# A change to a kernel

A Trainium2 kernel in raw Bass. Each change is traced through the code before it is run; then its result is given, and at the end why.

## The inputs

From the reference program:

~~~python
kernel_name = 'mk_flamingo_gated_d2_seqx_r8_1b7cf7'
~~~

The reference program's inputs, by name, type and shape:

~~~text
x: float32 [16, 128, 256]
ctx_2048: float32 [16, 128, 256]
mask_SxS2_bc0: bool [128, 128]
mask_BxS2_bk0: bool [16, 128]
g_xattn: float32 [2]
g_ffn: float32 [2]
L0_xattn_Wq: float32 [256, 256]
L0_xattn_bq: float32 [256]
L0_xattn_Wk: float32 [64, 256]
L0_xattn_bk: float32 [64]
L0_xattn_Wv: float32 [64, 256]
L0_xattn_bv: float32 [64]
L0_xattn_Wo: float32 [256, 256]
L0_xattn_bo: float32 [256]
L0_ffn_w_up: float32 [512, 256]
L0_ffn_w_down: float32 [256, 512]
L1_xattn_ln_w: float32 [256]
L1_xattn_ln_b: float32 [256]
L1_xattn_wq: float32 [2048, 256]
L1_xattn_wq_scale: float32 []
L1_xattn_q_in_scale: float32 [256]
L1_xattn_wqx: float32 [2048, 256]
L1_xattn_wqx_scale: float32 []
L1_xattn_qx_in_scale: float32 [256]
L1_xattn_wk: float32 [1024, 256]
L1_xattn_wk_scale: float32 []
L1_xattn_k_in_scale: float32 [256]
L1_xattn_wv: float32 [1024, 256]
L1_xattn_wv_scale: float32 []
L1_xattn_v_in_scale: float32 [256]
L1_xattn_w_kv_x: float32 [2048, 256]
L1_xattn_qln_w: float32 [128]
L1_xattn_qln_b: float32 [128]
L1_xattn_kln_w: float32 [128]
L1_xattn_kln_b: float32 [128]
L1_xattn_qxln_w: float32 [128]
L1_xattn_qxln_b: float32 [128]
L1_xattn_kxln_w: float32 [128]
L1_xattn_kxln_b: float32 [128]
L1_xattn_wproj: float32 [256, 4096]
L1_xattn_proj_w_scale: float32 []
L1_xattn_proj_in_scale: float32 []
L1_xattn_proj_smooth: float32 [4096]
L1_ffn_Wr: float32 [8, 256]
L1_ffn_Win: float32 [8, 512, 256]
L1_ffn_Wout: float32 [8, 256, 512]
~~~

## The kernel

This version passes the check below. Parts that the changes do not touch are left out, as marked.

~~~python
from contextlib import ExitStack
import numpy as np
import concourse.bass as bass
from concourse import mybir
from concourse.alu_op_type import AluOpType as ALU
ACT = mybir.ActivationFunctionType
AX = mybir.AxisListType.X
F32 = mybir.dt.float32
F16 = mybir.dt.float16
BF16 = mybir.dt.bfloat16
U16 = mybir.dt.uint16
U8 = mybir.dt.uint8
U32 = mybir.dt.uint32
I32 = mybir.dt.int32
P = 128
B = 16
D = 256
KD = D // P
# ... lines 19 to 22 left out
SLOT = 2 * D + 4
# ... lines 24 to 27 left out
        self.sem, self.per, self.lead = nc.alloc_semaphore(name), per, lead
    def prime(self, engine):
        engine.sem_inc(self.sem, self.per * self.lead)
    def at(self, i, k=None):
        return (i + self.lead) * self.per + (self.per if k is None else k)
class Chain:
    def __init__(self, nc, name, per):
        self.sem, self.per, self.name = nc.alloc_semaphore(name), per, name
    def start(self, engine, i):
        self.engine, self.i, self.n = engine, i, 0
    def link(self, instruction):
        instruction.then_inc(self.sem, 1)
        self.n += 1
        self.engine.wait_ge(self.sem, self.i * self.per + self.n)
    def end(self):
        assert self.n == self.per, f"chain {self.name}: {self.n} links"
class Pieces:
    def __init__(self, nc):
        self.nc, self.flags, self.pieces = nc, {}, {}
    def flag(self, name, owner, per=1, lead=1):
# ... lines 48 to 50 left out
    def piece(self, name, engine):
        def keep(f):
            self.pieces[(name, engine)] = f
            return f
        return keep
    def run(self, block, before, body, after, loop):
        for owner, hook in (("tensor", block.tensor), ("vector", block.vector), ("scalar", block.scalar),
                            ("gpsimd", block.gpsimd), ("sync", block.sync)):
            self.program(owner, hook, before, body, after, loop)
    def run_pipelined(self, block, orders, count, ahead, behind):
        def at(owner, i):
            return [(name, i + shift, *item) for name, shift, *item in orders(owner)]
# ... lines 63 to 87 left out
        name, _, item = word.partition(":")
# ... lines 89 to 94 left out
def prepare_common(nc, a):
# ... lines 96 to 106 left out
    t["blank"] = nc.alloc_sbuf_tensor("blank_slot", [P, SLOT], F16)
    t["slots"] = nc.dram_tensor("slots", [SLOTS, SLOT], F16, kind="Internal").ap()
    t["picked"] = nc.dram_tensor("picked", [2 * B * P, D], F32, kind="Internal").ap()
    number = nc.alloc_sbuf_tensor("token_number", [P, B], I32)
    loaded, made, cast, gated = (nc.alloc_semaphore(n) for n in ("common_loaded", "ident_made", "common_cast", "gates_made"))
    with nc.Block() as block:
        @block.sync
        def _(e):
            for q in range(4):
                e.dma_start(t["x"][:, 4 * q:4 * q + 4, :],
                            a["x"][4 * q:4 * q + 4].rearrange("b p d -> p b d")).then_inc(loaded, 16)
        @block.gpsimd
        def _(e):
# ... lines 120 to 130 left out
            e.iota(number[:, :], pattern=[[P, B]], base=0, channel_multiplier=1).then_inc(made, 1)
            e.memset(t["blank"][:, 0:2 * D], 0.0)
            e.memset(t["blank"][:, :].bitcast(F32)[:, D:D + 1], NOWHERE)
            e.memset(t["blank"][:, :].bitcast(F32)[:, D + 1:D + 2], 0.0).then_inc(made, 1)
# ... lines 135 to 138 left out
        def _(e):
            for n, g in enumerate((a["g_xattn"], a["g_ffn"])):
                e.dma_start(t["gates"][:, 2 * n:2 * n + 2],
                            g.unsqueeze(0).to_broadcast([P, 2])).then_inc(loaded, 16)
# ... lines 143 to 168 left out
def layer0(nc, a, t, ctx):
# ... lines 170 to 188 left out
    psum = [ctx.enter_context(nc.psum_tensor(f"ps0_{n}", [P, 512], F32)) for n in range(8)]
# ... lines 190 to 195 left out
    with nc.Block() as block:
        @block.sync
        def _(e):
            e.dma_start(bq[:, :], a["bq"]).then_inc(early, 16)
            e.dma_start(bo[:, :], a["bo"].unsqueeze(0).to_broadcast([P, D])).then_inc(early, 16)
            e.dma_start(wq[:, :, :], a["WqT"].rearrange("(k p) n -> p k n", p=P)).then_inc(early, 16)
            e.dma_start(causal8[:, :], a["causal"]).then_inc(early, 16)
            e.dma_start(pad8[:, :, :], a["padding"].unsqueeze(0).to_broadcast([P, B, P])).then_inc(early, 16)
# ... lines 204 to 207 left out
            e.dma_start(bv[:, :], a["bv"].unsqueeze(0).to_broadcast([P, G0 * HD0])).then_inc(wdone, 16)
# ... lines 209 to 234 left out
    def _(e, i):
        e.wait_ge(summed, 1)
        e.matmul(F1[:, 0:2], t["ones"][:, :], steps[:, 0, :], start=True, stop=True).then_inc(summed, 1)
    @s.piece("made", "tensor")
    def _(e, i):
        e.wait_ge(summed, 3)
        e.wait_ge(late, 16 * 7)
    @s.piece("late", "vector")
    def _(e, i):
        chain = Chain(nc, "w0_chain", 10)
# ... lines 245 to 263 left out
    S = psum[1:5]
    O = psum[5]
    stats = sb("stats_p", [P, 6])
    mv = sb("mv_p", [P, 2])
    spare = sb("spare", [P, 1])
    rstd = sb("rstd_p", [P, 1])
# ... lines 270 to 299 left out
    sig = s.flag
# ... lines 301 to 323 left out
    def _(e, i):
        c_p1.start(e, i)
        c_p1.link(e.bn_stats(stats[:, :], x[:, i, :]))
        e.memset(spare[:, :], 0.0)
        e.bn_aggr(mv[:, :], stats[:, :]).then_inc(p_stat.sem, 1)
        c_p1.end()
    c_p1g = Chain(nc, "c_p1g", 1)
    @s.piece("P1", "gpsimd")
    def _(e, i):
        c_p1g.start(e, i)
        e.wait_ge(p_stat.sem, p_stat.at(i))
        c_p1g.link(e.tensor_tensor(rstd[:, :], mv[:, 1:2], t["eps"][:, 0:1], ALU.add))
        e.tensor_tensor(rstd[:, :], rstd[:, :], t["half"][:, 0:1], ALU.pow).then_inc(p_rstd.sem, 1)
        e.wait_ge(pe_v.sem, pe_v.at(i - 1))
        e.tensor_copy(cT[:, :, :], ctxT[:, :, bass.ds(i * P, P)]).then_inc(p_ctx.sem, 1)
        c_p1g.end()
    @s.piece("XB", "gpsimd")
    def _(e, i):
        e.wait_ge(p_xn.sem, p_xn.at(i))
        e.tensor_tensor(x[:, i, :], x[:, i, :], gbo[:, :], ALU.add).then_inc(g_bias.sem, 1)
    @s.piece("P2", "vector")
    def _(e, i):
        e.wait_ge(p_rstd.sem, p_rstd.at(i))
        e.tensor_scalar(xn[:, :], x[:, i, :], mv[:, 0:1], rstd[:, 0:1], ALU.subtract, ALU.mult).then_inc(p_xn.sem, 1)
    @s.piece("P2", "tensor")
    def _(e, i):
        e.wait_ge(p_xn.sem, p_xn.at(i))
        e.wait_ge(p_v32.sem, p_v32.at(i - 1))
        for k in range(KD):
            last = e.transpose(xt_ps[:, k * P:(k + 1) * P], xn[:, k * P:(k + 1) * P], ident[:, :])
        last.then_inc(pe_xT.sem, 1)
    @s.piece("P2", "scalar")
    def _(e, i):
        e.wait_ge(pe_xT.sem, pe_xT.at(i))
        e.activation(xnT[:, :, :].rearrange("p k t -> p (k t)"), xt_ps[:, 0:D], ACT.Copy).then_inc(p_xT.sem, 1)
# ... lines 359 to 378 left out
    def _(e, i):
        e.wait_ge(a_part.sem, a_part.at(i))
        for hi, bias, n in ((Q_HI, bq, 0), (K_HI, bk, 2)):
            for m in range(KD):
                last = e.scalar_tensor_tensor(qk_part[:, hi + 1, m, :], xt_ps[:, (n + m) * P:(n + m + 1) * P],
                                              bias[:, m:m + 1], qk_part[:, hi, m, :], ALU.add, ALU.subtract)
# ... lines 385 to 388 left out
    def _(e, i):
        e.wait_ge(p_part.sem, p_part.at(i))
        for n, (q, k) in enumerate(((Q_HI, K_HI), (Q_LO, K_HI), (Q_HI, K_LO))):
            for j in range(4):
                e.dma_start(qk_in[n * GP:(n + 1) * GP, :, j * KD:(j + 1) * KD, :],
                            qk_part[j * GP:(j + 1) * GP, q:k + 1:k - q, :, :]).then_inc(d_stack.sem, 16)
# ... lines 395 to 404 left out
    def _(e, i):
        e.wait_ge(d_stack.sem, d_stack.at(i))
        e.wait_ge(pe_S.sem, pe_S.at(i - 1))
        for r in range(R0 // 2, R0):
            last = e.activation(kb[:, :, r, :], qk_in[:, 1, :, :], ACT.Copy, scale=pick[0:GS, r:r + 1])
        last.then_inc(a_in.sem, 1)
    @s.piece("P4", "tensor")
    def _(e, i):
        e.wait_ge(p_part.sem, p_part.at(i))
        for k in range(KD):
            last = e.matmul(xt_ps[:, 0:G0 * HD0], cT[:, k, :], wv[:, k, :], start=(k == 0), stop=(k == KD - 1))
        last.then_inc(pe_v.sem, 1)
    @s.piece("P4v", "vector")
    def _(e, i):
        e.wait_ge(pe_v.sem, pe_v.at(i))
        e.tensor_tensor(v32[:, :, 0, :], xt_ps[:, 0:G0 * HD0].rearrange("p (g d) -> p g d", g=G0),
                        bv[:, :].rearrange("p (g d) -> p g d", g=G0), ALU.add).then_inc(p_v32.sem, 1)
    c_v = Chain(nc, "c_v0", 1)
    @s.piece("P4w", "vector")
    def _(e, i):
# ... lines 425 to 427 left out
        twice = v32[:, :, :, :].to_broadcast([P, G0, 2, HD0])
        c_v.link(e.tensor_copy(vp[:, 0, :, :, 0, :], twice))
        e.tensor_copy(vp[:, 1, :, :, 0, :], vp[:, 0, :, :, 0, :])
        e.tensor_tensor(vp[:, 0, :, :, 1, :], twice, vp[:, 0, :, :, 0, :], ALU.subtract).then_inc(p_v.sem, 1)
        c_v.end()
    @s.piece("S", "tensor")
# ... lines 434 to 442 left out
    def _(e, i, g):
        e.wait_ge(pe_S.sem, pe_S.at(i, g + 1))
        e.tensor_reduce(nmax[:, g, :], S[g % 4][:, :].rearrange("p (r t) -> p r t", r=R0), AX, ALU.max,
                        negate=True).then_inc(v_max.sem, 1)
    @s.piece("S", "scalar")
    def _(e, i, g):
        e.wait_ge(v_max.sem, v_max.at(i, g + 1))
        for r in range(R0):
            last = e.activation(prob[:, g % 4, r, :], S[g % 4][:, r * P:(r + 1) * P], ACT.Exp,
                                bias=nmax[:, g, r:r + 1], accum_out=rowsum[:, g, r:r + 1])
        last.then_inc(a_exp.sem, 1)
    @s.piece("R", "vector")
    def _(e, i, g):
        e.wait_ge(a_exp.sem, a_exp.at(i, g + 1))
        e.reciprocal(rinv[:, g, :], rowsum[:, g, :]).then_inc(v_inv.sem, 1)
    @s.piece("R", "gpsimd")
    def _(e, i, g):
        e.wait_ge(v_inv.sem, v_inv.at(i, g + 1))
        e.tensor_tensor(prob[:, g % 4, :, :], prob[:, g % 4, :, :], spread(rinv[:, g, :], P),
                        ALU.mult).then_inc(g_norm.sem, 1)
    @s.piece("T", "tensor")
    def _(e, i, g):
        e.wait_ge(g_norm.sem, g_norm.at(i, g + 1))
        for r in range(R0):
            last = e.transpose(S[g % 4][:, r * P:(r + 1) * P], prob[:, g % 4, r, :], ident[:, :])
        last.then_inc(pe_T.sem, 1)
    @s.piece("T", "scalar")
    def _(e, i, g):
        e.wait_ge(pe_T.sem, pe_T.at(i, g + 1))
        e.activation(probT[:, 0, g % 4, :], S[g % 4][:, :], ACT.Copy).then_inc(a_PT.sem, 1)
    @s.piece("T", "vector")
    def _(e, i, g):
        e.wait_ge(a_PT.sem, a_PT.at(i, g + 1))
        e.tensor_tensor(probT[:, 1, g % 4, :], S[g % 4][:, :], probT[:, 0, g % 4, :], ALU.subtract).then_inc(v_PT.sem, 1)
    @s.piece("V", "tensor")
    def _(e, i, g):
# ... lines 479 to 485 left out
        for part in range(2):
            m = e.matmul(O[GP * j:GP * j + GP, :], vp[:, part, g, :, :, :].rearrange("p a b d -> p (a b d)"),
                         probT[:, part, g % 4, :], start=(part == 0), stop=(part == 1), tile_position=(0, GP * j))
# ... lines 489 to 491 left out
    def _(e, i, g):
        if g % 4 == 3:
            e.wait_ge(pe_O.sem, pe_O.at(i, g // 4 + 1))
            n = g // 4
            e.wait_ge(v_oT.sem, v_oT.at(i - 1) if n == 0 else v_oT.at(i, 1))
            e.activation(o_hi[:, :], O[:, :], ACT.Copy).then_inc(a_oh.sem, 1)
    @s.piece("Vs", "vector")
    def _(e, i, g):
        if g % 4 == 3:
# ... lines 501 to 503 left out
            e.scalar_tensor_tensor(oT[:, n, :, :].rearrange("p r t -> p (r t)"), o_hi[:, :], low_row[:, 0:1],
                                   O[:, :], ALU.mult, ALU.add).then_inc(v_oT.sem, 1)
    @s.piece("W", "tensor")
    def _(e, i):
        e.wait_ge(v_oT.sem, v_oT.at(i))
        e.wait_ge(a_hT.sem, a_hT.at(i - 1))
        for half in range(2):
            for r in range(R0):
                for part in range(2):
                    last = e.matmul(F0[:, 0:D], oT[:, half, r, :], wo[:, part, half, r, :],
                                    start=(half == r == part == 0), stop=(half == 1 and r == R0 - 1 and part == 1))
        last.then_inc(pe_W.sem, 1)
    @s.piece("Wv", "vector")
    def _(e, i):
        e.wait_ge(pe_W.sem, pe_W.at(i))
        e.wait_ge(g_bias.sem, g_bias.at(i))
        e.scalar_tensor_tensor(x[:, i, :], F0[:, 0:D], out_gate[:, 0:1], x[:, i, :], ALU.mult, ALU.add).then_inc(v_x1.sem, 1)
    c_f1 = Chain(nc, "c_f1", 1)
    @s.piece("F1", "vector")
    def _(e, i):
# ... lines 524 to 529 left out
        c_f1.end()
    c_f1g = Chain(nc, "c_f1g", 1)
    @s.piece("F1", "gpsimd")
    def _(e, i):
        c_f1g.start(e, i)
        e.wait_ge(f_stat.sem, f_stat.at(i))
        c_f1g.link(e.tensor_tensor(rstd_f[:, :], mv_f[:, 1:2], t["eps"][:, 0:1], ALU.add))
        e.tensor_tensor(rstd_f[:, :], rstd_f[:, :], t["half"][:, 0:1], ALU.pow).then_inc(f_rstd.sem, 1)
        c_f1g.end()
    @s.piece("F2", "vector")
    def _(e, i):
        e.wait_ge(f_rstd.sem, f_rstd.at(i))
        e.tensor_scalar(yn[:, :], x[:, i, :], mv_f[:, 0:1], rstd_f[:, 0:1], ALU.subtract,
                        ALU.mult).then_inc(f_yn.sem, 1)
    @s.piece("F2", "tensor")
    def _(e, i):
        e.wait_ge(f_yn.sem, f_yn.at(i))
        for k in range(KD):
            last = e.transpose(F0[:, k * P:(k + 1) * P], yn[:, k * P:(k + 1) * P], ident[:, :])
        last.then_inc(pe_yT.sem, 1)
    @s.piece("F2", "scalar")
    def _(e, i):
        e.wait_ge(pe_yT.sem, pe_yT.at(i))
        e.activation(ynT[:, :, :].rearrange("p k t -> p (k t)"), F0[:, 0:D], ACT.Copy).then_inc(a_yT.sem, 1)
    @s.piece("F3", "tensor")
    def _(e, i):
        e.wait_ge(a_yT.sem, a_yT.at(i))
        e.wait_ge(v_x2.sem, v_x2.at(i - 1))
        for k in range(KD):
            last = e.matmul(F1[:, 0:D], ynT[:, k, :], had1[:, k, :], start=(k == 0), stop=(k == KD - 1))
        last.then_inc(pe_h1.sem, 1)
    def quantise(e, chain, src, width, norm, c, rnd, out, done):
# ... lines 562 to 574 left out
        e.tensor_scalar(out, rnd, MAGIC, None, ALU.subtract).then_inc(done.sem, 1)
    c_f3 = Chain(nc, "c_f3", 5)
    @s.piece("F3q", "vector")
    def _(e, i):
        c_f3.start(e, i)
        e.wait_ge(pe_h1.sem, pe_h1.at(i))
        quantise(e, c_f3, F1[:, 0:D], D, D**-0.5, 0, rnd1[:, :], q1[:, :], v_q1)
        c_f3.end()
    @s.piece("F4", "tensor")
    def _(e, i):
        e.wait_ge(v_q1.sem, v_q1.at(i))
        for k in range(KD):
            last = e.transpose(F0[:, k * 64:(k + 1) * 64].bitcast(BF16), q1[:, k * P:(k + 1) * P], ident_b[:, :])
        last.then_inc(pe_q1.sem, 1)
    @s.piece("F4u", "tensor")
    def _(e, i):
        e.wait_ge(a_q1.sem, a_q1.at(i))
        for k in range(KD):
            last = e.matmul(F1[:, :], q1T[:, k, :], wup[:, k, :], start=(k == 0), stop=(k == KD - 1))
        last.then_inc(pe_up.sem, 1)
    c_f4 = Chain(nc, "c_f4", 1)
    @s.piece("F4", "scalar")
    def _(e, i):
        e.wait_ge(pe_q1.sem, pe_q1.at(i))
        e.activation(q1T[:, :, :].rearrange("p k t -> p (k t)"), F0[:, 0:P].bitcast(BF16), ACT.Copy).then_inc(a_q1.sem, 1)
    @s.piece("F4u", "scalar")
    def _(e, i):
        c_f4.start(e, i)
        e.wait_ge(pe_up.sem, pe_up.at(i))
        c_f4.link(e.activation(up[:, :], F1[:, :], ACT.Relu))
        e.activation(hid[:, :, :].rearrange("p k n -> p (k n)"), up[:, :], ACT.Square).then_inc(a_hid.sem, 1)
        c_f4.end()
    c_f4v = Chain(nc, "c_f4v", 2)
    @s.piece("F4", "vector")
    def _(e, i):
        c_f4v.start(e, i)
        c_f4v.link(e.tensor_scalar(quant[:, 3:4], quant[:, 0:1], w_scale[:, 0:1], 1.0 / 127.0, ALU.mult, ALU.mult))
        c_f4v.link(e.tensor_tensor(quant[:, 7:8], quant[:, 3:4], quant[:, 3:4], ALU.mult))
        c_f4v.end()
    c_f5 = Chain(nc, "c_f5", 1)
    @s.piece("F5v", "gpsimd")
    def _(e, i):
# ... lines 617 to 620 left out
        c_f5.link(e.tensor_tensor(fly[:, 1:4:2, :], hid[:, 0:4:2, :], hid[:, 1:4:2, :], ALU.subtract))
        e.tensor_tensor(hid[:, 0:2, :], fly[:, 0:2, :], fly[:, 2:4, :], ALU.add)
        e.tensor_tensor(hid[:, 2:4, :], fly[:, 0:2, :], fly[:, 2:4, :], ALU.subtract).then_inc(g_fly.sem, 1)
        c_f5.end()
    @s.piece("F5", "tensor")
    def _(e, i):
        e.wait_ge(g_fly.sem, g_fly.at(i))
        for k in range(KF):
            last = e.transpose(F0[:, k * P:(k + 1) * P], hid[:, k, :], ident[:, :])
        last.then_inc(pe_hT.sem, 1)
    @s.piece("F5", "scalar")
    def _(e, i):
        e.wait_ge(pe_hT.sem, pe_hT.at(i))
        e.wait_ge(pe_h2.sem, pe_h2.at(i - 1))
        e.activation(hidT[:, :, :].rearrange("p k t -> p (k t)"), F0[:, :], ACT.Copy).then_inc(a_hT.sem, 1)
    @s.piece("F6", "tensor")
    def _(e, i):
        e.wait_ge(a_hT.sem, a_hT.at(i))
        for k in range(KF):
            last = e.matmul(F1[:, k * P:(k + 1) * P], hidT[:, k, :], had2[:, :], start=True, stop=True)
        last.then_inc(pe_h2.sem, 1)
    c_f6 = Chain(nc, "c_f6", 6)
    @s.piece("F6q", "vector")
    def _(e, i):
        c_f6.start(e, i)
        e.wait_ge(pe_h2.sem, pe_h2.at(i))
        quantise(e, c_f6, F1[:, :], FF, FF**-0.5, 4, rnd2[:, :], q2[:, :], v_q2)
        c_f6.end()
    @s.piece("F7", "tensor")
    def _(e, i):
        e.wait_ge(v_q2.sem, v_q2.at(i))
        for k in range(KF):
            last = e.transpose(F1[:, k * 64:(k + 1) * 64].bitcast(BF16), q2[:, k * P:(k + 1) * P], ident_b[:, :])
        last.then_inc(pe_q2.sem, 1)
    @s.piece("F7d", "tensor")
    def _(e, i):
        e.wait_ge(a_q2.sem, a_q2.at(i))
        for k in range(KF):
            last = e.matmul(F1[:, 0:D], q2T[:, k, :], wdn[:, k, :], start=(k == 0), stop=(k == KF - 1))
        last.then_inc(pe_dn.sem, 1)
    @s.piece("F7", "scalar")
    def _(e, i):
        e.wait_ge(pe_q2.sem, pe_q2.at(i))
        e.activation(q2T[:, :, :].rearrange("p k t -> p (k t)"), F1[:, 0:2 * P].bitcast(BF16),
                     ACT.Copy).then_inc(a_q2.sem, 1)
    c_f7 = Chain(nc, "c_f7", 2)
    @s.piece("F7v", "vector")
    def _(e, i):
# ... lines 669 to 674 left out
        c_f7.end()
    def body(owner, i):
        return [(name, i + shift, *item) for name, shift, *item in order(ORDER0[owner])]
    def some(owner, i):
        return [step for step in body(owner, i) if 0 <= step[1] < B]
    def before(owner):
        return [(n, 0) for n in ("P1", "P2", "XB", "P3", "P3h", "P3v", "P3s", "P4", "P4v", "late", "P3k")] + [
            ("S", 0, 0), ("S", 0, 1), ("R", 0, 0)] + some(owner, 0) + [("made", 0)] + some(owner, 1)
    def after(owner):
        return some(owner, B - 1) + some(owner, B) + some(owner, B + 1)
    with nc.Block() as block:
        s.run(block, before, body, after, (2, B - 1))
G1, HD1 = 8, 128
J = 4
# ... lines 689 to 691 left out
F8_MAX = 448.0
F8_TINY = 2.0**-6
F8_SHIFT = 1.5 * 2.0**4
EXPONENT = 0x7F80
FILLS = 36
class Parting:
# ... lines 698 to 713 left out
            e.dma_start(self.like(n, src), src).then_inc(self.got[n % self.ring], 16)
    def wait_load(self, e, n):
        e.wait_ge(self.got[n % self.ring], 16 * (n // self.ring + 1))
    def wait_high(self, e, n):
        e.wait_ge(self.high, n + 1)
    def wait_low(self, e, n):
        e.wait_ge(self.low, n + 1)
    def high_part(self, scalar, n):
        part, factor = self.items[n][2][0], self.items[n][3]
        scalar.activation(part, self.like(n, part), ACT.Copy, scale=factor).then_inc(self.high, 1)
    def low_part(self, vector, n):
# ... lines 725 to 734 stand in the diff
def rounds(text, b, known):
    steps = []
    for j in range(J):
        for word in text.split():
            word, _, only = word.partition("@")
            if only and int(only.rstrip("+-")) != j:
                continue
            shift = only.count("+") - only.count("-") if only else word.count("+") - word.count("-")
            name, _, item = word.rstrip("+-").partition(":")
            items = (int(item),) if item else ()
            if only:
                if not known or 0 <= b + shift < B:
                    steps.append((name, b + shift, J * b + j) + items)
            elif not known or 0 <= J * b + j + shift < J * B:
                steps.append((name, J * b + j + shift, b + (j + shift) // J, (j + shift) % J) + items)
    return steps
def layer1_attention(nc, a, t, ctx):
# ... lines 752 to 755 left out
    wb = sb("w_proj_in", [P, KD, 2, J * W1], F16)
    wp = sb("w_proj_out", [P, 2, 32, D], F16)
    cx = sb("ctx_parts", [P, KD, 2, B * P], F16)
# ... lines 759 to 776 left out
    for name, k, c0, w, sc, centred in items:
        parts = [wb[:, k, hl, :].rearrange("p (j c) -> p j c", j=J)[:, :, c0:c0 + w] for hl in range(2)]
        work_items.append((a[name].rearrange("(k p) n -> p k n", p=P)[:, k, :], J * w, parts,
# ... lines 780 to 786 left out
    with nc.sbuf_tensor("raw1", [P, NRAW, 2048], F32) as raw, nc.sbuf_tensor("head_sum", [P, NRAW, 16], F32) as head_sum:
# ... lines 788 to 797 left out
        with nc.Block() as block:
            @block.sync
            def _(e):
# ... lines 801 to 803 left out
                e.dma_start(wsc[:, :], a["w_scales"].unsqueeze(0).to_broadcast([P, 5])).then_inc(small, 16)
                e.dma_start(psc[:, :], a["proj_in_scale"].unsqueeze(0).to_broadcast([P, 1])).then_inc(small, 16)
# ... lines 806 to 808 left out
            @block.scalar
# ... lines 810 to 815 left out
            @block.gpsimd
            def _(e):
                e.sem_clear(t["spent"])
                for n, (_, width, _, _, centred) in enumerate(work_items):
                    if centred:
# ... lines 821 to 823 left out
                        e.tensor_tensor(byhead, byhead, spread(head_sum[:, n % NRAW, 0:heads], HD1),
                                        ALU.subtract).then_inc(centred_, 1)
                e.wait_ge(centred_, centred_before(len(work_items)))
            @block.vector
            def _(e):
                chain = Chain(nc, "w1_chain", 15 + centred_before(len(work_items)))
# ... lines 830 to 854 left out
                    e.tensor_scalar(m, m, 1.0 / HD1, None, ALU.mult).then_inc(meant, 1)
                ahead = 2
                for n in range(-ahead, len(work_items)):
                    if n + ahead < len(work_items) and work_items[n + ahead][4]:
                        mean(n + ahead)
                    if n >= 0:
                        parting.wait_high(e, n)
                        parting.low_part(e, n)
                chain.end()
                parting.wait_low(e, len(work_items) - 1)
    xq = sb("xq", [P, KD, 4, 2 * P], BF16)
# ... lines 866 to 875 stand in the diff
    hn = sb("heads_n", [P, 3, 4, HD1])
    hT = sb("headsT", [P, 3, 4, P])
    v = sb("v1", [P, 2, 2, HD1])
    nmax, rowsum, rinv = sb("nmax1", [P, 2, 4]), sb("rowsum1", [P, 2, 4]), sb("rinv1", [P, 2, 4])
    prob, probT = sb("prob1", [P, 2, 4, P]), sb("probT1", [P, 2, 4, P])
    wide2, cb, ce = sb("wide2", [P, 8, P], BF16), sb("cb", [P, 8, P], BF16), sb("ce", [P, 8, P], BF16)
    total2 = sb("total2", [P, 8, P], BF16)
    catq = sb("catq", [P, 8, P], BF16)
    sig = s.flag
    pe_A, a_st, g_r = sig("pe_A", "tensor", 4), sig("a_st", "scalar", 3), sig("g_r", "gpsimd", 3)
    v_n, pe_hT = sig("v_n", "vector", 3), sig("pe_headsT", "tensor", 3)
    a_hT, a_v = sig("a_headsT", "scalar", 3), sig("a_v", "scalar")
    pe_S, v_mx, a_ex = sig("pe_S1", "tensor", 2), sig("v_mx1", "vector", 2), sig("a_ex1", "scalar", 2)
# ... lines 889 to 900 stand in the diff
        c_r1.link(e.bn_stats(stats[:, :], x[:, bass.ds(b, 1), :].rearrange("p b d -> p (b d)")))
        e.memset(spare[:, :], 0.0)
        e.bn_aggr(mv[:, :], stats[:, :]).then_inc(r_stat.sem, 1)
        c_r1.end()
    @s.piece("RS", "gpsimd")
    def _(e, b, i):
        c_r1g.start(e, b)
        e.wait_ge(r_stat.sem, r_stat.at(b))
        c_r1g.link(e.tensor_tensor(rstd[:, :], mv[:, 1:2], t["one_eps"][:, 0:1], ALU.mult))
        c_r1g.link(e.tensor_tensor(rstd[:, :], rstd[:, :], t["eps_eps"][:, 0:1], ALU.add))
        e.tensor_tensor(rstd[:, :], rstd[:, :], t["half"][:, 0:1], ALU.pow).then_inc(r_rstd.sem, 1)
        c_r1g.end()
    @s.piece("RN", "vector")
# ... lines 914 to 921 stand in the diff
        e.wait_ge(r_e.sem, r_e.at(b - 1))
        if not (isinstance(i, int) and i < 0):
            e.wait_ge(v_PT.sem, v_PT.at(i, 1))
        for k in range(KD):
            last = e.transpose(S[0][:, k * P:(k + 1) * P], rows[:, k * P:(k + 1) * P], ident[:, :])
        last.then_inc(r_T.sem, 1)
    @s.piece("RE", "scalar")
    def _(e, b, i):
# ... lines 930 to 960 stand in the diff
        if j == 0:
            e.wait_ge(r_xq.sem, r_xq.at(b))
        def project(out, which, c0, n):
            for k in range(KD):
                for hl in range(2):
                    last = e.matmul(out, xq[:, k, which, slot_at], wb[:, k, hl, w_at + c0:w_at + c0 + n],
                                    start=(k == 0 and hl == 0), stop=(k == KD - 1 and hl == 1))
            return last
        def project_context(out, c0, n):
            for k in range(KD):
                for part, hl in ((0, 0), (0, 1), (1, 0)):
                    last = e.matmul(out, cx[:, k, part, rows_at], wb[:, k, hl, w_at + c0:w_at + c0 + n],
                                    start=(k == 0 and part == hl == 0), stop=(k == KD - 1 and part == 1))
# ... lines 974 to 980 left out
        if n < 2:
            project(A[n][:, :], n, (Q_, QX_)[n], 512).then_inc(pe_A.sem, 1)
        else:
            project(A[n][:, 0:256], n, (K_, V_)[n - 2], 256)
            project_context(A[n][:, 256:512], (KX_, VX_)[n - 2], 256).then_inc(pe_A.sem, 1)
    @s.piece("ST", "scalar")
    def _(e, i, b, j, n):
        e.wait_ge(pe_A.sem, pe_A.at(i, PLACE[n]))
        for h in range(4):
            last = e.activation(squares[:, 4 * n + h, :], A[n][:, h * HD1:(h + 1) * HD1], ACT.Square, scale=HD1**-0.5,
                                accum_out=hss[:, 4 * n + h:4 * n + h + 1])
        last.then_inc(a_st.sem, 1)
    c_su = [Chain(nc, f"c_su{n}", 1) for n in range(3)]
    @s.piece("SU", "gpsimd")
    def _(e, i, b, j, n):
# ... lines 996 to 1000 left out
        c_su[n].end()
    @s.piece("N", "vector")
    def _(e, i, b, j, n):
        e.wait_ge(g_r.sem, g_r.at(i, PLACE[n]))
        e.tensor_tensor(hn[:, n, :, :], A[n][:, :].rearrange("p (h d) -> p h d", h=4),
                        spread(hr[:, 4 * n:4 * n + 4], HD1), ALU.mult).then_inc(v_n.sem, 1)
    @s.piece("TQ", "tensor")
    def _(e, i, b, j, n):
        e.wait_ge(v_n.sem, v_n.at(i, PLACE[n]))
        for h in range(4):
            last = e.transpose(A[n][:, h * P:(h + 1) * P], hn[:, n, h, :], ident[:, :])
        last.then_inc(pe_hT.sem, 1)
    @s.piece("TQ", "scalar")
    def _(e, i, b, j, n):
        e.wait_ge(pe_hT.sem, pe_hT.at(i, PLACE[n]))
        for h0, h1, c in (((0, 4, 0),), ((0, 4, 2),), ((0, 2, 4), (2, 4, 6)))[n]:
            last = e.activation(hT[:, n, h0:h1, :].rearrange("p h t -> p (h t)"), A[n][:, h0 * P:h1 * P],
                                ACT.Identity, bias=hln[:, c + 1:c + 2], scale=hln[:, c:c + 1])
        last.then_inc(a_hT.sem, 1)
    @s.piece("VE", "scalar")
    def _(e, i, b, j):
        e.wait_ge(pe_A.sem, pe_A.at(i))
        e.wait_ge(pe_O.sem, pe_O.at(i - 1))
        e.activation(v[:, 0, :, :].rearrange("p h d -> p (h d)"), A[3][:, 0:256], ACT.Copy, scale=wsc[:, 3:4])
        e.activation(v[:, 1, :, :].rearrange("p h d -> p (h d)"), A[3][:, 256:512], ACT.Copy,
                     scale=1.0 / CTX_UP).then_inc(a_v.sem, 1)
# ... lines 1027 to 1033 stand in the diff
            last = e.matmul(S[kind][:, h * P:(h + 1) * P], hT[:, kind, h, :], hT[:, 2, 2 * kind + h // 2, :],
                            start=True, stop=True)
        last.then_inc(pe_S.sem, 1)
    @s.piece("SC", "vector")
    def _(e, i, b, j, kind):
        e.wait_ge(pe_S.sem, pe_S.at(i, kind + 1))
        e.tensor_reduce(nmax[:, kind, :], S[kind][:, :].rearrange("p (h t) -> p h t", h=4), AX, ALU.max,
                        negate=True).then_inc(v_mx.sem, 1)
    @s.piece("SC", "scalar")
    def _(e, i, b, j, kind):
        e.wait_ge(v_mx.sem, v_mx.at(i, kind + 1))
        for h in range(4):
            last = e.activation(prob[:, kind, h, :], S[kind][:, h * P:(h + 1) * P], ACT.Exp,
                                bias=nmax[:, kind, h:h + 1], accum_out=rowsum[:, kind, h:h + 1])
        last.then_inc(a_ex.sem, 1)
    @s.piece("R", "vector")
    def _(e, i, b, j, kind):
        e.wait_ge(a_ex.sem, a_ex.at(i, kind + 1))
        e.reciprocal(rinv[:, kind, :], rowsum[:, kind, :]).then_inc(v_iv.sem, 1)
    @s.piece("R", "gpsimd")
    def _(e, i, b, j, kind):
        e.wait_ge(v_iv.sem, v_iv.at(i, kind + 1))
        e.tensor_tensor(prob[:, kind, :, :], prob[:, kind, :, :], spread(rinv[:, kind, :], P),
                        ALU.mult).then_inc(g_p.sem, 1)
    @s.piece("PT", "tensor")
    def _(e, i, b, j, kind):
        e.wait_ge(g_p.sem, g_p.at(i, kind + 1))
        for h in range(4):
            last = e.transpose(S[kind][:, h * P:(h + 1) * P], prob[:, kind, h, :], ident[:, :])
        last.then_inc(pe_PT.sem, 1)
    @s.piece("PT", "vector")
    def _(e, i, b, j, kind):
        e.wait_ge(pe_PT.sem, pe_PT.at(i, kind + 1))
        e.tensor_copy(probT[:, kind, :, :].rearrange("p h t -> p (h t)"), S[kind][:, :]).then_inc(v_PT.sem, 1)
    @s.piece("PV", "tensor")
    def _(e, i, b, j, kind):
        e.wait_ge(a_v.sem, a_v.at(i))
        e.wait_ge(v_PT.sem, v_PT.at(i, kind + 1))
        for g in range(2):
# ... lines 1073 to 1079 stand in the diff
        e.tensor_tensor(wide2[:, 4 * kind:4 * kind + 4, :], O[kind][:, :].rearrange("p (h t) -> p h t", h=4),
                        spread(inv_smooth[:, 4 * j + 16 * kind:4 * j + 16 * kind + 4], P), ALU.mult).then_inc(v_qm.sem, 1)
    @s.piece("Q", "vector")
# ... lines 1083 to 1098 stand in the diff
        n = 0
        for kind in range(2):
            for h in range(4):
                for hl in range(2):
                    last = e.matmul(A[1][:, 0:D], catq[:, 4 * kind + h, :], wp[:, hl, 4 * j + 16 * kind + h, :], start=(n == 0), stop=(n == 15))
                    n += 1
        last.then_inc(pe_out.sem, 1)
    @s.piece("O", "vector")
    def _(e, i, b, j):
        e.wait_ge(pe_out.sem, pe_out.at(i))
        row = x[:, bass.ds(b, 1), :].rearrange("p b d -> p (b d)")
        e.scalar_tensor_tensor(row, A[1][:, 0:D], out_gate[:, 0:1], row, ALU.mult, ALU.add).then_inc(v_x.sem, 1)
    filled = t["filled"] = nc.alloc_semaphore("slots_filled")
    @s.piece("blank", "sync")
    def _(e):
        for n in range(FILLS):
            rows = t["slots"].rearrange("(n q p) w -> n p q w", n=FILLS, p=P)[n]
            e.dma_start(rows, t["blank"][:, :].unsqueeze(1).to_broadcast(list(rows.shape))).then_inc(filled, 16)
# ... lines 1117 to 1124 stand in the diff
TILES = 2 * B // TS + NE - 1
WORD = 8
WORDS = -(-TILES // WORD)
SHELF = B * P
GROUP = 4
def layer1_experts(nc, a, t, out, ctx):
    def sb(name, shape, dt=F32):
        return ctx.enter_context(nc.sbuf_tensor(name, shape, dt))
    def sem(name):
        return nc.alloc_semaphore(name)
    x, gates, ident, token = t["x"], t["gates"], t["ident"], t["token"]
# ... lines 1136 to 1139 left out
    share = sb("share", [P, 2, B])
    owner = sb("tile_owner", [P, WORDS * WORD])
# ... lines 1142 to 1147 left out
    NG = B // GROUP
# ... lines 1149 to 1158 left out
    stats, mv, rstd = rb("stats_m", [P, 2, GROUP, 6]), rb("mv_m", [P, 2, GROUP, 2]), rb("rstd_m", [P, 2, GROUP])
    rows, u = rb("rows_m", [P, 2, GROUP, D]), rb("rowsT32", [P, 2, GROUP, KD, P])
    packet = rb("packet", [P, B, SLOT], F16)
    logit, same, hide, number = (rb(n, [P, GROUP, NE]) for n in ("logit", "same", "hide", "number"))
    first, second = rb("first", [P, GROUP, NE]), rb("second", [P, GROUP, NE])
    most, place = rb("most", [P, 2, B]), rb("place", [P, 2, GROUP])
    picks, before = rb("picks", [P, 2, GROUP, NE], BF16), rb("picks_before", [P, NG + 1, NE], BF16)
    tally = rb("tally", [P, 2, NE])
    shelf, pos = rb("shelf", [P, NE]), rb("pos", [P, GROUP, NE])
    at, at_u = rb("at", [P, 2, GROUP]), rb("at_u", [P, NG, 2, GROUP], U32)
    gap = rb("gap", [P, 3, B])
# ... lines 1170 to 1172 left out
    prior = rb("prior", [P, NE + 1, NE])
# ... lines 1174 to 1181 left out
    with nc.Block() as block:
        @block.sync
        def _(e):
            e.dma_start(wr[:, :, :], a["WrT"].rearrange("(k p) n -> p k n", p=P)).then_inc(s_small, 16)
            parting.load(e)
        @block.scalar
        def _(e):
# ... lines 1189 to 1191 left out
            for g in range(NG):
                for j in range(0, GROUP, 2):
# ... lines 1194 to 1199 left out
                    e.activation(packet[:, i:i + 2, 0:D], rows[:, g % 2, j:j + 2, :], ACT.Copy).then_inc(s_u, 1)
# ... lines 1201 to 1204 left out
        @block.gpsimd
        def _(e):
            def rates(g):
                e.wait_ge(s_stat, g + 1)
                e.tensor_tensor(rstd[:, g % 2, :], mv[:, g % 2, :, 1], t["eps"][:, 0:GROUP], ALU.add).then_inc(s_makes, 1)
                e.wait_ge(s_makes, makes + g + 1)
                e.tensor_tensor(rstd[:, g % 2, :], rstd[:, g % 2, :], t["half"][:, 0:GROUP], ALU.pow).then_inc(s_rstd, 1)
# ... lines 1212 to 1218 left out
            e.memset(reach[:, NE:NE + 1], float(NE * SHELF - 2 * B * P))
# ... lines 1220 to 1229 left out
            e.tensor_copy(packet[:, :, :].bitcast(F32)[:, :, D:D + 1].rearrange("p b o -> p (b o)"),
                          token[:, 0:B]).then_inc(s_makes, 1)
# ... lines 1232 to 1236 left out
            for g in range(NG):
# ... lines 1238 to 1241 left out
                for j in range(GROUP):
                    for which in range(2):
                        e.indirect_dma_start(
                            out=slots[:, :], out_offset=bass.IndirectOffsetOnAxis(ap=at_u[:, g, which, j:j + 1], axis=0),
                            in_=packet[:, GROUP * g + j, :], in_offset=None, bounds_check=NE * SHELF - 1,
                            oob_is_err=False).then_inc(s_sent, 16)
        @block.tensor
        def _(e):
            e.wait_ge(s_small, 16)
            def turn(g):
                for j in range(GROUP):
# ... lines 1253 to 1256 left out
                    for k in range(KD):
                        last = e.transpose(bank[2 * (g % 2) + j // 2][:, (j % 2 * KD + k) * P:(j % 2 * KD + k + 1) * P],
                                           rows[:, g % 2, j, k * P:(k + 1) * P], ident[:, :])
# ... lines 1260 to 1285 left out
        @block.vector
        def _(e):
            chain = Chain(nc, "c_route", 21 * NG + 13)
            chain.start(e, 0)
            def statistics(g):
# ... lines 1291 to 1293 left out
                for j in range(GROUP):
                    last = e.bn_aggr(mv[:, g % 2, j, :], stats[:, g % 2, j, :])
                last.then_inc(s_stat, 1)
            def normal(g):
                e.wait_ge(s_rstd, g + 1)
                for j in range(GROUP):
# ... lines 1300 to 1303 left out
                    e.tensor_scalar(rows[:, g % 2, j, :], x[:, i, :], mv[:, g % 2, j, 0:1], rstd[:, g % 2, j:j + 1],
                                    ALU.subtract, ALU.mult).then_inc(s_row, 1)
            def low_half(g):
                for j in range(0, GROUP, 2):
                    i = GROUP * g + j
                    e.wait_ge(s_u, i + 2)
                    e.tensor_tensor(packet[:, i:i + 2, D:2 * D], rows[:, g % 2, j:j + 2, :], packet[:, i:i + 2, 0:D],
                                    ALU.subtract).then_inc(s_lo, 1)
# ... lines 1312 to 1357 left out
            e.tensor_tensor(gap[:, 0, :], most[:, 1, :], most[:, 0, :], ALU.subtract).then_inc(s_gap, 1)
# ... lines 1359 to 1362 left out
            chain.link(e.tensor_scalar(tiles[:, :], tiles[:, :], MAGIC, None, ALU.subtract))
# ... lines 1364 to 1368 left out
            chain.link(e.tensor_reduce(owner[:, :], ge[:, :, 0:NE], AX, ALU.add))
# ... lines 1370 to 1373 left out
            chain.link(e.scalar_tensor_tensor(eights[0:1, :], owner[0:1, :], -1.0, eights[0:1, :], ALU.add, ALU.mult))
            e.tensor_scalar(owner[:, :], owner[:, :], -1.0, float(NE + 1), ALU.mult, ALU.add)
# ... lines 1376 to 1384 left out
            chain.end()
# ... lines 1386 to 1398 left out
    with nc.Block() as block:
        @block.sync
        def _(e):
            e.wait_ge(s_sent, 16 * 2 * B)
            for n in range(TILES):
# ... lines 1404 to 1407 left out
                e.dma_start(taken[:, n % RING, :, :],
                            slots[bass.ds(row, TR), :].rearrange("(s p) w -> p s w", p=P)).then_inc(got[n % RING], 16)
        @block.tensor
        def _(e):
# ... lines 1412 to 1426 left out
            def hidden(n):
                e.wait_ge(s_xT, n + 1)
                mine = expert(n)
                for m in range(KF):
                    if n >= 2 and m % 2 == 0:
                        e.wait_ge(s_h, 2 * (n - 2) + m // 2 + 1)
                    for k in range(KD):
                        for part, hl in ((0, 0), (0, 1), (1, 0)):
                            w = win[:, hl, bass.ds(mine, 1), k, m * P:(m + 1) * P].rearrange("p e n -> p (e n)")
                            last = e.matmul(Hb[2 * (n % 2) + m // 2][:, m % 2 * TR:(m % 2 + 1) * TR], w,
                                            xT[:, n % 2, part * KD + k, :],
                                            start=(k == 0 and part == hl == 0), stop=(k == KD - 1 and part == 1))
                    if m % 2:
                        last.then_inc(s_H, 1)
            def down(n):
# ... lines 1442 to 1444 left out
                for h in range(TS):
                    for m in range(KF):
                        if h == 0 and m % 2 == 0:
                            e.wait_ge(s_hh, 4 * n + 2 * (m // 2) + 2)
                        for part, hl in ((0, 0), (0, 1), (1, 0)):
                            w = wout[:, hl, bass.ds(mine, 1), m, :].rearrange("p e n -> p (e n)")
                            last = e.matmul(Yb[n % 2][:, h * D:(h + 1) * D], hh[:, n % 2, part, m, h * P:(h + 1) * P], w,
                                            start=(m == 0 and part == hl == 0), stop=(m == KF - 1 and part == 1))
# ... lines 1453 to 1462 left out
        @block.vector
        def _(e):
# ... lines 1465 to 1469 left out
            def aim(n):
# ... lines 1471 to 1473 left out
                e.tensor_scalar(other[:, n % RING, :], note[:, :, D + 1:D + 2].rearrange("p s o -> p (s o)"),
                                owner[:, n:n + 1], float(B * P), ALU.not_equal, ALU.mult).then_inc(s_to, 1)
# ... lines 1476 to 1478 left out
            def parts(n):
                if n >= 2:
                    e.wait_ge(s_Y, n - 1)
                for q in range(2):
# ... lines 1483 to 1486 left out
                    e.tensor_tensor(hh[:, n % 2, 1, two, :], h32[:, n % 2, two, :], hh[:, n % 2, 0, two, :],
                                    ALU.subtract).then_inc(s_hh, 1)
# ... lines 1489 to 1495 left out
        @block.scalar
# ... lines 1497 to 1512 left out
        @block.gpsimd
        def _(e):
            for n in range(TILES):
                e.wait_ge(s_y, n + 1)
                e.wait_ge(s_to, 2 * n + 2)
                for h in range(TS):
                    e.indirect_dma_start(
                        out=picked[:, :], out_offset=bass.IndirectOffsetOnAxis(ap=to[:, n % RING, h:h + 1], axis=0),
# ... lines 1521 to 1524 left out
    s_back, s_sum, s_store = [sem(f"z_back{n}") for n in range(B // STEP)], sem("z_sum"), sem("z_store")
    with nc.Block() as block:
        @block.sync
        def _(e):
            for n in range(RING):
                e.wait_ge(put[n], 16 * TS * len(range(n, TILES, RING)))
            for n in range(B // STEP):
                for which in range(2):
                    rows = picked.rearrange("(w b p) d -> w p b d", w=2, p=P)
                    e.dma_start(back[:, which, STEP * n:STEP * (n + 1), :],
                                rows[which, :, STEP * n:STEP * (n + 1), :]).then_inc(s_back[n], 16)
# ... lines 1536 to 1539 left out
            e.wait_ge(s_store, 16 * (B // STEP))
# ... lines 1541 to 1569 left out
def lay_out(v):
# ... lines 1571 to 1590 left out
    rows = np.arange(P)
# ... lines 1592 to 1619 left out
~~~

## The check

Each version is built for the chip and then run in the instruction-level simulator with its race detector on. The run must end, and the outputs must be finite and agree with the reference within bounds. A version can fail by a data race, a semaphore race, a deadlock, NaN or inf, wrong values, a read of memory that it has not written, or a refusal by the build. The simulator fills memory that was never written with NaN and refuses most reads of bytes that still belong to an earlier tile.

## Change 1, to the kernel above

~~~diff
--- before.py
+++ after.py
@@ -725,10 +725,10 @@
         (high, low), factor = self.items[n][2], self.items[n][3]
         vector.scalar_tensor_tensor(low, self.like(n, low), factor, high, ALU.mult, ALU.subtract).then_inc(self.low, 1)
 ORDER1 = {
-    "tensor": "PT:1- A:2+ SC:0 SC:1 A:0+ O-- PV:1- A:1+ PT:0 TQ:2+ A:3+ RT@2++ PV:0 TQ:0+ TQ:1+",
-    "vector": "PT:1- QS-- RU@2+ SC:0 SC:1 N:2+ R:0 RN@2++ O-- R:1 RS@1++ RQ@1+ QM:1- PT:0 N:0+ N:1+ Q- QM:0",
-    "scalar": "ST:2+ SC:0 SC:1 ST:0+ VE ST:1+ TQ:2+ RE@2++ TQ:0+ TQ:1+ RA:0@3++ RA:1@0+",
-    "gpsimd": "SU:2+ R:0 R:1 SU:0+ SU:1+ RS@1++ RP@1+ QA-",
+    "tensor": "A:2+ SC:0 SC:1 A:0+ O-- PV:1- A:1+ PT:0 TQ:2+ A:3+ RT@0++ PV:0 TQ:0+ PT:1 TQ:1+",
+    "vector": "SC:0 SC:1 N:2+ R:0 O-- R:1 RN@0++ RQ:0@0+ RQ:1@1+ RQ:2@2+ RS@3+++ QM:1- PT:0 N:0+ N:1+ PT:1 Q- QM:0",
+    "scalar": "ST:2+ SC:0 SC:1 VE ST:0+ ST:1+ TQ:2+ RE@0++ TQ:0+ TQ:1+ RA:0@0++ RA:1@1++ RA:2@2++ RA:3@3++",
+    "gpsimd": "SU:2+ R:0 R:1 SU:0+ SU:1+ RS@3+++",
     "sync": "",
 }
 PLACE = {2: 1, 0: 2, 1: 3, 3: 4}
@@ -866,10 +866,6 @@
     stats, mv, rstd, spare = sb("stats_r", [P, 6]), sb("mv_r", [P, 2]), sb("rstd_r", [P, 1]), sb("spare_r", [P, 1])
     rows, rowsT = sb("rows_n", [P, D]), sb("rowsT_n", [P, KD, P])
     yr, yb, ye, yt = (sb(n, [P, 8, P], BF16) for n in ("y_rows", "yb", "ye", "yt"))
-    def float8_grid(e, chain, y, b16, e16):
-        chain.link(e.tensor_scalar(b16, y, F8_MAX, -F8_MAX, ALU.min, ALU.max))
-        chain.link(e.tensor_scalar(e16.bitcast(U16), b16.bitcast(U16), EXPONENT, None, ALU.bitwise_and))
-        return e.tensor_scalar(e16, e16, F8_TINY, F8_SHIFT, ALU.max, ALU.mult)
     s = Pieces(nc)
     A, S, O = bank[0:4], bank[4:6], bank[6:8]
     squares, hss, hr = sb("squares", [P, 12, HD1], BF16), sb("head_squares", [P, 12]), sb("head_rstd", [P, 12])
@@ -889,12 +885,11 @@
     v_iv, g_p = sig("v_iv1", "vector", 2), sig("g_p1", "gpsimd", 2)
     pe_PT, v_PT = sig("pe_PT1", "tensor", 2), sig("v_PT1", "vector", 2)
     v_qm = sig("v_qm", "vector", 2)
-    v_grid, g_add = sig("v_grid", "vector"), sig("g_add", "gpsimd")
     pe_O, v_q, pe_out, v_x = sig("pe_O1", "tensor", 2), sig("v_catq", "vector"), sig("pe_out", "tensor"), sig("v_x3", "vector", 1, 3)
     r_stat, r_rstd, r_n = sig("r_stat", "vector"), sig("r_rstd", "gpsimd"), sig("r_n", "vector")
     r_T, r_e, r_u = sig("r_T", "tensor"), sig("r_e", "scalar"), sig("r_u", "scalar")
-    r_grid, r_add, r_xq = sig("r_grid", "vector"), sig("r_add", "gpsimd"), sig("r_xq", "vector")
-    c_r1, c_r1g, c_r3 = Chain(nc, "c_r1", 1), Chain(nc, "c_r1g", 2), Chain(nc, "c_r3", 2)
+    r_clip, r_xq = sig("r_clip", "vector"), sig("r_xq", "vector")
+    c_r1, c_r1g, c_r3 = Chain(nc, "c_r1", 1), Chain(nc, "c_r1g", 2), Chain(nc, "c_r3", 3)
     @s.piece("RS", "vector")
     def _(e, b, i):
         c_r1.start(e, b)
@@ -914,8 +909,8 @@
     def _(e, b, i):
         e.wait_ge(r_rstd.sem, r_rstd.at(b))
         e.wait_ge(r_T.sem, r_T.at(b - 1))
-        e.tensor_scalar(rows[:, :], x[:, bass.ds(b, 1), :].rearrange("p b d -> p (b d)"), mv[:, 0:1], rstd[:, 0:1],
-                        ALU.subtract, ALU.mult).then_inc(r_n.sem, 1)
+        e.scalar_tensor_tensor(rows[:, :], x[:, bass.ds(b, 1), :].rearrange("p b d -> p (b d)"), mv[:, 0:1],
+                               rstd[:, 0:1].to_broadcast([P, D]), ALU.subtract, ALU.mult).then_inc(r_n.sem, 1)
     @s.piece("RT", "tensor")
     def _(e, b, i):
         e.wait_ge(r_n.sem, r_n.at(b))
@@ -930,31 +925,31 @@
         e.wait_ge(r_T.sem, r_T.at(b))
         e.activation(rowsT[:, :, :].rearrange("p k t -> p (k t)"), S[0][:, 0:D], ACT.Copy).then_inc(r_e.sem, 1)
     @s.piece("RA", "scalar")
-    def _(e, b, i, k):
-        e.wait_ge(r_e.sem, r_e.at(b))
-        e.wait_ge(r_grid.sem, r_grid.at(b - 1))
-        for c in range(4):
+    def _(e, b, i, q):
+        e.wait_ge(r_clip.sem, r_clip.at(b - 1))
+        k = q // 2
+        for c in range(2 * (q % 2), 2 * (q % 2) + 2):
             last = e.activation(yr[:, 4 * k + c, :], rowsT[:, k, :], ACT.Identity,
                                 bias=row_b[:, k, c:c + 1], scale=row_w[:, k, c:c + 1])
-        if k == KD - 1:
+        if q == 3:
             last.then_inc(r_u.sem, 1)
     @s.piece("RQ", "vector")
-    def _(e, b, i):
-        c_r3.start(e, b)
-        e.wait_ge(r_u.sem, r_u.at(b))
-        float8_grid(e, c_r3, yr[:, :, :], yb[:, :, :], ye[:, :, :]).then_inc(r_grid.sem, 1)
-        c_r3.end()
-    @s.piece("RP", "gpsimd")
-    def _(e, b, i):
-        e.wait_ge(r_grid.sem, r_grid.at(b))
-        e.tensor_tensor(yt[:, :, :], yb[:, :, :], ye[:, :, :], ALU.add).then_inc(r_add.sem, 1)
-    @s.piece("RU", "vector")
-    def _(e, b, i):
-        e.wait_ge(r_add.sem, r_add.at(b))
-        if not (isinstance(b, int) and b < 2):
-            e.wait_ge(pe_A.sem, pe_A.at(J * (b - 2) + J - 1))
-        e.tensor_tensor(xq[:, :, :, bass.ds(b % 2 * P, P)].rearrange("p k s t -> p (k s) t"), yt[:, :, :],
-                        ye[:, :, :], ALU.subtract).then_inc(r_xq.sem, 1)
+    def _(e, b, i, q):
+        if q == 0:
+            c_r3.start(e, b)
+            e.wait_ge(r_u.sem, r_u.at(b))
+            e.tensor_scalar(yb[:, :, :], yr[:, :, :], F8_MAX, -F8_MAX, ALU.min, ALU.max).then_inc(r_clip.sem, 1)
+            e.wait_ge(r_clip.sem, r_clip.at(b))
+            c_r3.link(e.tensor_scalar(ye[:, :, :].bitcast(U16), yb[:, :, :].bitcast(U16), EXPONENT, None, ALU.bitwise_and))
+        if q == 1:
+            c_r3.link(e.tensor_scalar(ye[:, :, :], ye[:, :, :], F8_TINY, F8_SHIFT, ALU.max, ALU.mult))
+            c_r3.link(e.tensor_tensor(yt[:, :, :], yb[:, :, :], ye[:, :, :], ALU.add))
+        if q == 2:
+            if not (isinstance(b, int) and b < 2):
+                e.wait_ge(pe_A.sem, pe_A.at(J * (b - 2) + J - 1))
+            e.tensor_tensor(xq[:, :, :, bass.ds(b % 2 * P, P)].rearrange("p k s t -> p (k s) t"), yt[:, :, :],
+                            ye[:, :, :], ALU.subtract).then_inc(r_xq.sem, 1)
+            c_r3.end()
     @s.piece("A", "tensor")
     def _(e, i, b, j, n):
         rows_at, slot_at, w_at = bass.ds(b * P, P), bass.ds(b % 2 * P, P), j * W1
@@ -1027,7 +1022,7 @@
     @s.piece("SC", "tensor")
     def _(e, i, b, j, kind):
         e.wait_ge(a_hT.sem, a_hT.at(i))
-        if kind == 0 and j == J - 1 and not (isinstance(b, int) and b + 2 >= B):
+        if kind == 0 and j == 1 and not (isinstance(b, int) and b + 2 >= B):
             e.wait_ge(r_e.sem, r_e.at(b + 2))
         e.wait_ge(v_PT.sem, v_PT.at(i - 1, kind + 1))
         for h in range(4):
@@ -1073,7 +1068,7 @@
             last = e.matmul(O[kind][:, g * 2 * P:(g + 1) * 2 * P], v[:, kind, g, :],
                             probT[:, kind, 2 * g:2 * g + 2, :], start=True, stop=True)
         last.then_inc(pe_O.sem, 1)
-    c_q = Chain(nc, "c_q", 2)
+    c_q = Chain(nc, "c_q", 4)
     @s.piece("QM", "vector")
     def _(e, i, b, j, kind):
         e.wait_ge(pe_O.sem, pe_O.at(i, kind + 1))
@@ -1083,16 +1078,12 @@
     def _(e, i, b, j):
         c_q.start(e, i)
         e.wait_ge(v_qm.sem, v_qm.at(i))
-        float8_grid(e, c_q, wide2[:, :, :], cb[:, :, :], ce[:, :, :]).then_inc(v_grid.sem, 1)
+        c_q.link(e.tensor_scalar(cb[:, :, :], wide2[:, :, :], F8_MAX, -F8_MAX, ALU.min, ALU.max))
+        c_q.link(e.tensor_scalar(ce[:, :, :].bitcast(U16), cb[:, :, :].bitcast(U16), EXPONENT, None, ALU.bitwise_and))
+        c_q.link(e.tensor_scalar(ce[:, :, :], ce[:, :, :], F8_TINY, F8_SHIFT, ALU.max, ALU.mult))
+        c_q.link(e.tensor_tensor(total2[:, :, :], cb[:, :, :], ce[:, :, :], ALU.add))
+        e.tensor_tensor(catq[:, :, :], total2[:, :, :], ce[:, :, :], ALU.subtract).then_inc(v_q.sem, 1)
         c_q.end()
-    @s.piece("QA", "gpsimd")
-    def _(e, i, b, j):
-        e.wait_ge(v_grid.sem, v_grid.at(i))
-        e.tensor_tensor(total2[:, :, :], cb[:, :, :], ce[:, :, :], ALU.add).then_inc(g_add.sem, 1)
-    @s.piece("QS", "vector")
-    def _(e, i, b, j):
-        e.wait_ge(g_add.sem, g_add.at(i))
-        e.tensor_tensor(catq[:, :, :], total2[:, :, :], ce[:, :, :], ALU.subtract).then_inc(v_q.sem, 1)
     @s.piece("O", "tensor")
     def _(e, i, b, j):
         e.wait_ge(v_q.sem, v_q.at(i))
@@ -1117,8 +1108,8 @@
     def part(owner, first, last):
         return [step for b in range(first, last) for step in rounds(ORDER1[owner], b, True)]
     with nc.Block() as block:
-        s.run(block, lambda owner: ([("blank",)] if owner == "sync" else []) + part(owner, -2, 1),
-              lambda owner, b: rounds(ORDER1[owner], b, False), lambda owner: part(owner, B - 2, B + 1), (1, B - 2))
+        s.run(block, lambda owner: ([("blank",)] if owner == "sync" else []) + part(owner, -3, 1),
+              lambda owner, b: rounds(ORDER1[owner], b, False), lambda owner: part(owner, B - 3, B + 1), (1, B - 3))
 W_UP = 64.0
 TS = 2
 TR = TS * P
~~~

### Trace

**Step 1. Hunks in order.**
- `ORDER1`: `QS`, `QA`, `RU`, `RP` go. `PT:1` moves into its own round, `RS` to `@3+++`, `RN`/`RT`/`RE` to `@0++`. `RQ` becomes three items and `RA` four.
- `float8_grid` is removed.
- Flags `v_grid`, `g_add`, `r_grid`, `r_add` go and `r_clip` comes. `c_r3` takes 3 links.
- `RN` becomes `scalar_tensor_tensor` with a broadcast `rstd`.
- `RA` handles two of the eight `yr` rows per item. It drops `r_e.at(b)` and waits for `r_clip.at(b - 1)`.
- `RQ` does clip, mask, scale, add and subtract on vector, touching `yb`, `ye`, `yt`, `xq`.
- `SC` on tensor waits for `r_e` at `j == 1`.
- `Q` does all five operations with `c_q` at 4 links.
- The prologue starts at -3 and the loop is `(1, B - 3)`.

**Step 2. Parsing and trip ranges.** `RQ:0@0+` partitions into `RQ:0` and `0+`: j = 0, shift 1, item 0. The tuple is `("RQ", b+1, 4b, 0)`, which fits `_(e, b, i, q)`. `RS@3+++` first acts at b = -3 as `RS(0)`. `RN(0)` is at b = -2 and `RQ(0)` at b = -1, j = 0 to 2. The first `A` (i = 0) is at b = -1, j = 3, after `RQ:2`. Taking the stop as exclusive, as in layer 0, the loop ends at b = 12, where `RS` takes batch 15. The epilogue filters by `0 <= b + shift < B`. The ranges agree.

**Step 3. Chain counts.** `c_r3` links once in `q == 0` and twice in `q == 1`, so `end` in `q == 2` sees 3. `c_q` sees 4. Both asserts hold.

**Step 4. `PT:1` in its own round: is `probT[:, 1]` overwritten while `PV:1` reads it?** In round i tensor issues `PV:1-` (i-1), later `PT:1` (i). The vector copy waits for `pe_PT.at(i, 2)`. Matmuls complete in program order, as the Trainium skill's TensorE page states, so `PV:1` has finished. For bank `O[1]`, `PV:1` (i) waits for `v_PT.at(i, 2)`, incremented after `QM:1-` (i-1) in the same vector round. That closes as well.

**Step 5. Does the new order deadlock?** Vector `PT:1` needs tensor `PT:1`, which follows `TQ:0+`; that needs `v_n` from `N:0+`, earlier on vector. Scalar `VE` needs `pe_O.at(i - 1)` from `PV:1-`, which precedes tensor work fed by this round's `ST:0+`. `RT(b+2)` waits for `v_PT.at(4b, 1)`; vector `PT:0` comes after `RN` and `RQ:0`. `RQ:0(b+1)` needs `r_u(b+1)`, issued by scalar at (b-1, 3). Scalar `RA:0(b+2)` needs `r_clip(b+1)`, from vector at (b, 0). No cycle appears in the printed lines. Some waits of `A` lie in lines left out.

**Step 6. Bank `S[0]` between `RT` and `SC:0`.** For b = 0, `RT(2)` writes `S[0]` at j = 0 after `PT:0` was copied out. `RE(2)` reads it in that round, and `SC:0` at i = 1 waits for `r_e.at(2)`. At b = 13 the awaited batch is 15, and from b = 14 on the wait is skipped. This move matches the new place of `RT`.

**Step 7. `mv`, `rstd`, `rows`.** `RS(b+3)` at j = 3 follows `RN(b+2)` at j = 0. `RN` waited for `r_rstd`, so gpsimd had finished reading the old `mv`. The gpsimd rewrite of `rstd` waits for the later vector increment `r_stat`. The new `RN` has one pointer scalar and two SBUF tensor inputs, all starting at partition 0. It is legal, and it computes (x - mean)·rstd as before.

**Step 8. `RQ` buffers.** `yb` to `ye` is ordered by `e.wait_ge(r_clip.sem, r_clip.at(b))`, the next three results by links. `xq` slot (b+1)%2 is rewritten after `pe_A.at(4(b-1)+3)`, the last `A` of batch b-1. `RA` rewrites `yr` after `r_clip.at(b - 1)`, the clip being its only reader. These close.

**Step 9. `catq` and `wide2`.** `Q-` in round r writes `catq` for r-1. Its predecessor's reader, tensor `O` (r-2), was awaited by vector `O--` through `pe_out` earlier in that round. `QM:0` writes `wide2` after the clip's link. Closed.

**Step 10. `rowsT`: what replaces the dropped `r_e.at(b)`?** The writer is `e.activation(rowsT[:, :, :]..., S[0][:, 0:D], ACT.Copy).then_inc(r_e.sem, 1)`. The reader is `e.activation(yr[:, 4 * k + c, :], rowsT[:, k, :], ACT.Identity, ...)`. Both are on scalar. `RA` now waits only for `r_clip.at(b - 1)`, a vector increment about the previous batch.

First trip, b = -2, j = 0: `ST`, `SC`, `VE` and `TQ` are filtered out because their i is negative. The scalar list for that round is exactly `RE(0)`, `RA:0(0)`. `RA:0` waits for `r_clip.at(-1)`, which the primed lead already satisfies. So two adjacent activations write and read `rowsT[:, 0, :]` with no wait on the writer's completion.

**Step 11. Could another wait carry it?** In a middle round, b = 5, j = 0, scalar runs `RE(7)`, `TQ:0+`, `TQ:1+`, `RA:0(7)`. `TQ` waits for `pe_hT`, which comes from `v_n`, `g_r` and `a_st`; both `ST` increments precede `RE`. Tensor first waits for `r_e.at(7)` at j = 1, in `SC:0`. So no chain from `RE(7)`'s completion reaches `RA:0`. `RA:1` to `RA:3` in steady rounds are covered through `SC:0`, `v_mx` and scalar `SC`. In the prologue rounds b = -2 and -1 no such chain exists before them.

**Step 12. Is a same-engine order enough?** The Trainium skill's VectorE page reports stale same-engine reads after writes without a semaphore, including for a ScalarE accumulator output used as the next operation's scale. FIFO issue is therefore not completion. The kernel itself treats ScalarE so: `c_f4.link` waits between `Relu` writing `up` and `Square` reading it. The removed line did the same for `rowsT`.

**Step 13. Weighing.** Schedule, counters, banks and operands close on the printed lines. The one open dependency is `RE` to `RA:0`, present from the first prologue trip on every schedule. An ordering report should come before wrong values. The forecast is a data race on `rowsT`. The remaining doubt is whether the detector accepts in-order ScalarE execution for this pair.

Verdict before the run: it fails with a data race (chance of passing: 20 in 100).

### Result

The version failed with a data race.

~~~text
RaceCondition: Single-core race (core 0)
READ(rowsT_n) without proper synchronization with prior op WRITE(rowsT_n) which is Activation instruction #902, but this READ is only synchronized with Activation instructions through #901.
Prior Instruction I-5572 : ACT Activation wait:S[r_T]>=2 out=[dt.float32@rowsT_n_set:[[256, 128], [1, 256]]] in=[dt.float32@ps1_4_set:[[512, 128], [1, 256]], 0, 1, 0] func=ActivationFunctionType.Copy  update:S[r_e]++1
Current Instruction I-5574 : ACT Activation wait:S[r_clip]>=1 out=[dt.bfloat16@y_rows_set:[[1024, 128], [1, 128]]] in=[dt.float32@rowsT_n_set:[[256, 128], [1, 128]], dt.float32@row_b_set:[[8, 128], [1, 1]], dt.float32@row_w_set:[[8, 128], [1, 1]], 0] func=ActivationFunctionType.Identity 
~~~

## Trying a fix

Step 10 found this fault. Instruction I-5572, Activation #902, is RE writing rowsT_n with its increment of r_e; I-5574 is RA:0 reading it behind r_clip only, synchronized through #901. The repair makes scalar wait for r_e.at(b) before RA reads, as the removed line did.

~~~diff
--- before.py
+++ after.py
@@ -927,4 +927,5 @@
     @s.piece("RA", "scalar")
     def _(e, b, i, q):
+        e.wait_ge(r_e.sem, r_e.at(b))
         e.wait_ge(r_clip.sem, r_clip.at(b - 1))
         k = q // 2
~~~

Every RA item now waits for the increment of RE of its own batch, issued earlier on scalar, so the read of rowsT is ordered and the wait adds no cycle. No chain or flag count changes. The remaining risk is a second race hidden by the first, most likely among the moved RS, RN and PT:1 pieces or the exp of SC against left-out lines; steps 4 and 6 to 9 found the orders they looked at closed, but did not look at the exp of SC. Chance of passing: 77 in 100.

The patched version failed with a data race.

~~~text
RaceCondition: Single-core race (core 0)
WRITE(rowsT_n) without proper synchronization with prior op READ(rowsT_n) which is Activation instruction #906, but this WRITE is only synchronized with Activation instructions through #902.
Prior Instruction I-5580 : ACT Activation out=[dt.bfloat16@y_rows_set+384:[[1024, 128], [1, 128]]] in=[dt.float32@rowsT_n_set:[[256, 128], [1, 128]], dt.float32@row_b_set+3:[[8, 128], [1, 1]], dt.float32@row_w_set+3:[[8, 128], [1, 1]], 0] func=ActivationFunctionType.Identity 
Current Instruction I-5590 : ACT Activation wait:S[r_T]>=3 out=[dt.float32@rowsT_n_set:[[256, 128], [1, 256]]] in=[dt.float32@ps1_4_set:[[512, 128], [1, 256]], 0, 1, 0] func=ActivationFunctionType.Copy  update:S[r_e]++1
~~~

### A second try, on top of the first

The first fault is gone: RA now follows RE of its batch. A second one that it hid shows, in the other direction. I-5580, Activation #906, is RA:1(0) reading rowsT_n; I-5590 is RE(1) overwriting it behind r_T>=3, which is r_T.at(1), with scalar known only through #902, RE(0). Before the change, vector ran RQ of the previous batch, which waits for r_u, ahead of RN, so RN, RT and RE inherited that order. The new ORDER1 puts RN@0++ before RQ:0@0+, and RE(1) is issued before vector's r_u.at(0) wait can matter to it. RE can supply its own wait for r_u.at(b - 1), which the last read in RA:3(b - 1) increments. Waiting there guards the overwrite directly and keeps the new order.

~~~diff
--- before.py
+++ after.py
@@ -924,4 +924,5 @@
     def _(e, b, i):
         e.wait_ge(r_T.sem, r_T.at(b))
+        e.wait_ge(r_u.sem, r_u.at(b - 1))
         e.activation(rowsT[:, :, :].rearrange("p k t -> p (k t)"), S[0][:, 0:D], ACT.Copy).then_inc(r_e.sem, 1)
     @s.piece("RA", "scalar")
~~~

RA:3(b - 1) stands one round before RE(b) on scalar, so all eight reads of rowsT are complete and no cycle arises. For batch 0, r_u.at(-1) is 1, which the primed lead meets. No count changes. The buffers yb, ye, yt and yr, the statistics and bank S[0] close through links, r_stat, r_rstd, r_clip, r_T, r_e and v_PT on recounting. What remains is a further hidden race that rests on left-out lines. Chance of passing: 86 in 100.

The patched version passed the check.

The run confirms that the two waits together pass the check; the patched version was not run on a chip. It cures both orderings and keeps the whole new schedule, undoing one deleted line. With the first wait alone the check failed; the second alone was not run. In steady rounds `TQ:2+` before `RE`, likely through `SU`'s left-out lines, already orders the overwrite. `RT` on tensor could carry `r_u.at(b - 1)` instead.

## Why change 1 failed

Same-engine issue order does not make a read-after-write safe: the Trainium skill's VectorE page says so and the detector enforces it here. Before the change, `RA` itself waited for `r_e.at(b)`. The second run shows that the detector asks the same of an overwrite after a read; it does not show that a chip would be harmed by that pair.

Harm on a chip is unclear. The page measured stale reads of a tail and of a ScalarE accumulator output, but `RA:0` reads the first 128 of 256 columns.

The trace in hindsight. Steps 10 to 12 decided it, and the first message confirms the pair. Step 13 is false in "The one open dependency is `RE` to `RA:0`": step 11 itself left later `RA` items open in the prologue, and `RE(1)` overwriting `rowsT` after batch 0's reads had no chain either, as the second run shows. Step 11 goes too far for one item: in round -1, `ST:2+` and `TQ:2+` stand between `RE(1)` and `RA:3(1)`, a chain that likely covers it through `SU`'s left-out lines. The patched version guards both directions. Step 13's doubt whether the detector accepts in-order ScalarE for this pair is settled: it does not. Step 5 left waits of `A` open because lines are left out.

To carry over. When a reordering of pieces drops a wait between a write and a read on one engine, check that another wait carries the writer's completion, in the prologue too, where primed leads are met at once. Check also the overwrite of the same buffer by the next batch: moving pieces can lose that order although no wait in the overwriting piece is removed, as with `RN` placed ahead of `RQ:0`.
